# A change to a kernel

A Trainium2 kernel in raw Bass for eight cores. Each change is traced through the code before it is run; then its result is given, and at the end why.

## The inputs

From the reference program:

~~~python
kernel_name = 'mk_seq_preln_d1_jaxref_1024_80472a'
def setup_inputs(seed: int = 0):
    np.random.seed(seed)
    _w = jnp.asarray
    def _L0_attn_setup():
        import jax, jax.numpy as jnp
        import numpy as np
        B, S, D, H, DH, FF = (4, 4096, 1024, 16, 64, 4096)
        EPS = 1e-06
        def _layer_norm(x, g, b):
            m = jnp.mean(x, axis=-1, keepdims=True)
            v = jnp.mean(jnp.square(x - m), axis=-1, keepdims=True)
            return (x - m) * jax.lax.rsqrt(v + 1e-05) * g + b
        key = jax.random.key(seed)
        ks = jax.random.split(key, 8)
        s = 0.02
        return {'src': jax.random.normal(ks[0], (B, S, D), dtype=jnp.float32), 'Wq': jax.random.normal(ks[1], (D, H * DH), dtype=jnp.float32) * s, 'bq': jnp.zeros((H * DH,), jnp.float32), 'Wk': jax.random.normal(ks[2], (D, H * DH), dtype=jnp.float32) * s, 'bk': jnp.zeros((H * DH,), jnp.float32), 'Wv': jax.random.normal(ks[3], (D, H * DH), dtype=jnp.float32) * s, 'bv': jnp.zeros((H * DH,), jnp.float32), 'Wo': jax.random.normal(ks[4], (H * DH, D), dtype=jnp.float32) * s, 'bo': jnp.zeros((D,), jnp.float32), 'W1': jax.random.normal(ks[5], (D, FF), dtype=jnp.float32) * s, 'b1': jnp.zeros((FF,), jnp.float32), 'W2': jax.random.normal(ks[6], (FF, D), dtype=jnp.float32) * s, 'b2': jnp.zeros((D,), jnp.float32), 'g1': jnp.ones((D,), jnp.float32), 'be1': jnp.zeros((D,), jnp.float32), 'g2': jnp.ones((D,), jnp.float32), 'be2': jnp.zeros((D,), jnp.float32)}
    _L0_attn_in = _L0_attn_setup()
    def _L0_ffn_setup():
        import jax, jax.numpy as jnp
        import numpy as np
        R = 64
        key = jax.random.key(seed)
        k1, k2, k3 = jax.random.split(key, 3)
        B, S, D_IN, D_OUT = (8, 4096, 1024, 1024)
        x = jax.random.normal(k1, (B, S, D_IN), dtype=jnp.float32)
        weight = jax.random.normal(k2, (D_OUT, D_IN), dtype=jnp.float32) * (1.0 / np.sqrt(D_IN))
        disha = jax.random.normal(k3, (R, D_OUT), dtype=jnp.float32) * 0.01
        return {'x': x, 'weight': weight, 'disha': disha}
    _L0_ffn_in = _L0_ffn_setup()
    _d = {
        "L0_attn_src": _L0_attn_in["src"],
        "L0_attn_Wq": _L0_attn_in["Wq"],
        "L0_attn_bq": _L0_attn_in["bq"],
        "L0_attn_Wk": _L0_attn_in["Wk"],
        "L0_attn_bk": _L0_attn_in["bk"],
        "L0_attn_Wv": _L0_attn_in["Wv"],
        "L0_attn_bv": _L0_attn_in["bv"],
        "L0_attn_Wo": _L0_attn_in["Wo"],
        "L0_attn_bo": _L0_attn_in["bo"],
        "L0_attn_W1": _L0_attn_in["W1"],
        "L0_attn_b1": _L0_attn_in["b1"],
        "L0_attn_W2": _L0_attn_in["W2"],
        "L0_attn_b2": _L0_attn_in["b2"],
        "L0_attn_g1": _L0_attn_in["g1"],
        "L0_attn_be1": _L0_attn_in["be1"],
        "L0_attn_g2": _L0_attn_in["g2"],
        "L0_attn_be2": _L0_attn_in["be2"],
        "L0_ffn_weight": _L0_ffn_in["weight"],
        "L0_ffn_disha": _L0_ffn_in["disha"],
    }
    _x0 = _d["L0_attn_src"]
    _d["L0_attn_src"] = jax.random.normal(jax.random.fold_in(jax.random.key(seed), 1), (8, 4096, 1024), dtype=_x0.dtype)
    del _x0
    return _d
~~~

## The kernel

This version passes the check below. Parts that the changes do not touch are left out, as marked.

~~~python
import contextlib
import numpy as np
import ml_dtypes
import concourse.bass as bass
import concourse.mybir as mybir
from concourse.bass_utils import run_bass_kernel_spmd
F32 = mybir.dt.float32
BF16 = mybir.dt.bfloat16
U8 = mybir.dt.uint8
AF = mybir.ActivationFunctionType
ALU = mybir.AluOpType
S, D, P, T, H, DH, FF = 4096, 1024, 128, 32, 16, 64, 4096
NCH = D // P
NFCH = FF // P
NSUP = T // 2
NG = T // 4
HALF = 512
EPS_LN = 1e-5
EPS_Z = 1e-6
BF = np.dtype(ml_dtypes.bfloat16)
def build_nc():
# ... lines 22 to 33 left out
    b1_d = nc.dram_tensor("b1c", [P, NFCH], F32, kind="ExternalInput").ap()
# ... lines 35 to 41 left out
    idb_d = nc.dram_tensor("identb", [P, P], BF16, kind="ExternalInput").ap()
    one_d = nc.dram_tensor("onesb", [P, P], BF16, kind="ExternalInput").ap()
    out_d = nc.dram_tensor("out", [S, D], F32, kind="ExternalOutput").ap()
    qt_d = nc.dram_tensor("qt_s", [NSUP, P, 2, NCH, P], BF16, kind="Internal").ap()
# ... lines 46 to 48 left out
    with es:
# ... lines 50 to 53 left out
        def VB(off, n):
            return av[:, off:off + 2 * n].bitcast(BF16)
        def chunks(v):
            return v.rearrange("p (c s) -> p c s", c=NCH)
        w2_v = [VB(2048 * c, D) for c in range(NFCH)]
        REG = [65536 + 16384 * r for r in range(6)]
        w1_v = [chunks(VB(REG[j], NCH * D)) for j in range(4)]
        m_v = chunks(VB(REG[4], NCH * D))
        wf_v = chunks(VB(REG[5], NCH * D))
        wk_v = chunks(VB(REG[1], NCH * D))
        wv_v = chunks(VB(REG[4], NCH * D))
        wq_v = chunks(VB(REG[5], NCH * D))
        wo_v = chunks(VB(REG[2], NCH * D))
        W = 163840
        srcT = [chunks(VB(REG[3], NCH * 512)), chunks(VB(REG[3] + 8192, NCH * 512)),
                chunks(VB(W + 53248, NCH * 512))]
        xbuf = [VF(W, D), VF(W + 4096, D)]
        zf = VF(W + 8192, D)
        kacc = VF(W + 12288, D)
        xbst = VF(W + 16384, D)
        be2b = VF(W + 20480, D)
        kbf = [VB(W + 24576, D), VB(W + 26624, D)]
        vbf = [VB(W + 28672, D), VB(W + 30720, D)]
        srcbf = [VB(W + 32768, D), VB(W + 34816, D)]
        kahi, kalo = srcbf
        qst = [VB(W + 36864 + 4096 * h, 2 * D).rearrange("p (u c s) -> p u c s", u=4, c=4)
               for h in range(2)]
        zq = [VB(2048 * 31, 512), VB(2048 * 31 + 1024, 512)]
        bk1b = VF(W + 45056, D)
        eq = [VB(W + 49152, 512), VB(W + 50176, 512)]
        ebf, ebl = VB(W + 51200, D), VB(W + 20480, D)
        xe = [VF(2048 * (16 + 2 * k), D) for k in range(6)]
        kx = [VB(2048 * 28, D), VB(2048 * 29, D)]
        zf1, ebf1 = VF(2048 * 14, D), VB(2048 * 30, D)
        bkrow, onerow = VF(0, D)[0:1, :], VF(4096, P)[0:1, :]
        slot = [VF(W + 4096 * k, D) for k in range(6)]
        g1b, be1b = VF(W + 24576, D), VF(W + 28672, D)
        bob = VB(W + 57344, D)
        nb = VB(W + 34816, D)
        g2b = VF(W + 36864, D)
        dsh2 = g2b
        x1T = [chunks(VB(W + 45056, NCH * 256)), chunks(VB(W + 40960, NCH * 256))]
        hT = [VB(W + 49152 + 512 * k, 256) for k in range(3)]
        qs = VB(W + 51200, 2 * D).rearrange("p (u c s) -> p u c s", u=2, c=NCH)
        qs1 = VB(W + 20480, 2 * D).rearrange("p (u c s) -> p u c s", u=2, c=NCH)
        nT = chunks(VB(W + 55296, D))
        b2b = VB(W + 32768, D)
        ksb = VB(W + 59392, D).rearrange("p (c s) -> p c s", c=NCH)
# ... lines 102 to 108 stand in the diff
        b1c = VF(o + 512, NFCH)
        mrc = VF(o + 640, 2 * T).rearrange("p (k t) -> p k t", k=2)
        m0c, r0c = VF(o + 640, T), VF(o + 768, T)
        nm0c = VF(o + 896, T)
        bqc, bq1c = VF(o + 1024, NCH), VF(o + 1056, NCH)
        bvc, kscol = VF(o + 1088, NCH), VF(o + 1120, NCH)
        bnst = [VF(o + 1152 + 48 * k, 12).rearrange("p (k n) -> p k n", k=2) for k in range(6)]
        mvu = [VF(o + 1440 + 8 * k, 2) for k in range(2)]
        mvt = [VF(o + 1456 + 8 * k, 2) for k in range(2)]
        mvx = [VF(o + 1472 + 8 * k, 2) for k in range(2)]
        ru = [VF(o + 1488 + 4 * k, 1) for k in range(2)]
        rt = [VF(o + 1496 + 4 * k, 1) for k in range(2)]
        rx = [VF(o + 1504 + 4 * k, 1) for k in range(2)]
        ec, km1, kez, mhc = [VF(o + 1512 + 4 * k, 1) for k in range(4)]
        nc.const_aps.register(F32, EPS_LN, ec[:, 0:1])
        nc.const_aps.register(F32, -1.0, km1[:, 0:1])
        nc.const_aps.register(F32, EPS_Z, kez[:, 0:1])
        psY = es.enter_context(nc.psum_tensor("psY", [P, 2048], F32))
        psH = es.enter_context(nc.psum_tensor("psH", [P, 1024], F32))
        psS = es.enter_context(nc.psum_tensor("psS", [P, 1024], F32))
        psK, psV = psY[:, 0:1024], psY[:, 1024:2048]
        ybank = [psY[:, 512 * k:512 * (k + 1)] for k in range(4)]
# ... lines 131 to 139 left out
        s_id, s_const, s_rows = sema("id_in"), sema("const_in"), sema("rows_in")
# ... lines 141 to 152 left out
        s_out = [sema("out0"), sema("out1")]
# ... lines 154 to 157 left out
        a_src, a_tr, a_ev, a_k, a_v, a_z = (sema("a_src"), sema("a_tr"), sema("a_ev"),
                                            sema("a_k"), sema("a_v"), sema("a_z"))
        a_ke, a_kb, a_vb, a_kv, a_ks, a_xb = (sema("a_ke"), sema("a_kb"), sema("a_vb"),
# ... lines 161 to 169 left out
        b_h, b_g, b_y, b_yd = sema("b_h"), sema("b_g"), sema("b_y"), sema("b_yd")
        b_src, b_bo, b_at, b_t, b_bnt, b_mvt, b_rt = (sema("b_src"), sema("b_bo"), sema("b_at"),
                                                      sema("b_t"), sema("b_bnt"), sema("b_mvt"),
                                                      sema("b_rt"))
        b_gt, b_x1, b_x1b, b_b2, b_tx, b_xT = (sema("b_gt"), sema("b_x1"), sema("b_x1b"),
                                               sema("b_b2"), sema("b_tx"), sema("b_xT"))
        b_den, b_de, b_rc, b_qh = sema("b_den"), sema("b_de"), sema("b_rc"), sema("b_qh")
        b_u, b_bnu, b_mvu, b_ru, b_gu, b_xa = (sema("b_u"), sema("b_bnu"), sema("b_mvu"),
                                               sema("b_ru"), sema("b_gu"), sema("b_xa"))
        b_bnx, b_mvx, b_rx, b_n, b_tn, b_nT, b_wf, b_o = (
            sema("b_bnx"), sema("b_mvx"), sema("b_rx"), sema("b_n"), sema("b_tn"), sema("b_nT"),
            sema("b_wf"), sema("b_o"))
        e_cen, e_tn, e_nT, s_oe = sema("e_cen"), sema("e_tn"), sema("e_nT"), sema("oe_out")
        b_ws, b_et, b_eu, b_ex = sema("b_ws"), sema("b_et"), sema("b_eu"), sema("b_ex")
# ... lines 184 to 189 stand in the diff
                return VF(W + (55296, 34816)[k % 2], HALF)
            return slot[2 * (j % 3) + 1][:, HALF * (k % 2):HALF * (k % 2 + 1)]
        def qbuf(j):
            return qs1 if j == 1 else qs
        def k_bank(t):
            return [psK, psV, psH.ap(), psK][t] if t < 4 else psK
        def v_bank(t):
            return [psV, psH.ap(), psK, psV][t] if t < 4 else psV
        QL = NCH * NG - 10
        q_last = [sbank[0], ybank[2], ybank[3]]
# ... lines 200 to 215 left out
        def k_free(eng, t, done):
            if t >= 6:
                eng.wait_ge(done, t - 1)
            elif t >= 4:
# ... lines 220 to 228 left out
        def sync_a(sy):
            def x_load(t):
# ... lines 231 to 233 left out
                elif t >= 8:
# ... lines 235 to 281 left out
        def pool_a(gp):
            def k_sum(t):
# ... lines 284 to 286 left out
                else:
                    gp.wait_ge(a_ks, t)
                    gp.tensor_tensor(kacc[:, :], kacc[:, :], k_buf(t)[:, :],
                                     ALU.add).then_inc(a_ks, 1)
            def w2_load(c):
                gp.dma_start(w2_v[c][:, :], w2_d[c * P:(c + 1) * P, :]).then_inc(s_w2, 16)
            def w_load(t):
# ... lines 294 to 300 left out
                elif 16 <= t < 24:
# ... lines 302 to 304 left out
                elif 24 <= t < 29:
# ... lines 306 to 308 left out
            for w in range(NCH):
                gp.dma_start(wv_v[:, w, :], wv_d[w * P:(w + 1) * P, :]).then_inc(s_wv[w], 16)
# ... lines 311 to 322 left out
        def q_exp(sc, n):
# ... lines 324 to 327 left out
            sc.activation(eq[n % 2][:, :], q_bank(n), AF.Exp, bias=bqc[:, c:c + 1])
            sc.activation(zq[n % 2][:, :], q_bank(n), AF.Identity,
                          bias=bq1c[:, c:c + 1]).then_inc(a_qe, 1)
# ... lines 331 to 335 left out
        def act_a(sc):
            def rstd(t):
                sc.wait_ge(a_var, t + 1)
                sc.activation(r0c[:, t:t + 1], r0c[:, t:t + 1], AF.Ln, bias=EPS_LN).then_inc(a_ln, 1)
                sc.wait_ge(a_ln, t + 1)
                sc.activation(r0c[:, t:t + 1], r0c[:, t:t + 1], AF.Exp,
                              scale=-0.5).then_inc(a_rstd, 1)
            def k_exp(t):
# ... lines 344 to 346 left out
                elif t >= 2:
                    sc.wait_ge(a_kb, t - 1)
                sc.activation(e_buf(t)[:, :], z_buf(t)[:, :], AF.Exp, bias=-1.0).then_inc(a_ke, 1)
            def v_out(t):
                sc.wait_ge(a_v, t + 1)
                if t >= 2:
                    sc.wait_ge(a_kv, t - 1)
                sc.activation(vbf[t % 2][:, :], v_bank(t), AF.Copy).then_inc(a_vb, 1)
            def evac(t):
# ... lines 356 to 363 stand in the diff
            rstd(0)
            rstd(1)
            evac(0)
            evac(1)
            rstd(2)
            evac(2)
            rstd(3)
# ... lines 371 to 373 left out
            rstd(4)
# ... lines 375 to 377 left out
            rstd(5)
# ... lines 379 to 381 left out
            rstd(6)
            sc.wait_ge(a_mem, 6)
            for t in range(4, T):
                if 5 <= t < T - 2:
                    rstd(t + 2)
# ... lines 387 to 422 left out
        def dve_a(v):
            def stats(t):
                p = t % 2
                x_done(v, t)
                if t >= 2:
                    v.wait_ge(a_var, t - 1)
                v.bn_stats(bnst[p][:, 0, :], x_buf(t)[:, 0:512])
                v.bn_stats(bnst[p][:, 1, :], x_buf(t)[:, 512:1024]).then_inc(a_bn, 1)
                v.wait_ge(a_bn, t + 1)
                v.bn_aggr(mrc[:, :, t], bnst[p][:, :, :]).then_inc(a_var, 1)
            def norm(t):
                if t >= 8:
                    v.wait_ge(s_tr[t % 2], 16 * (t // 2 - 3))
                elif t >= 2:
# ... lines 437 to 440 left out
            def x_be2(t):
                if t == 0:
                    v.wait_ge(s_be2, 16)
                if t >= 9:
                    v.wait_ge(s_xbst, 16 * (t - 8))
                elif t < 8:
                    v.wait_ge(a_src, t + 1)
                v.tensor_tensor(xbst[:, :] if t >= 8 else x_buf(t)[:, :], x_buf(t)[:, :],
                                be2b[:, :], ALU.add).then_inc(a_xb, 1)
            def k_in(t):
                v.wait_ge(a_k, t + 1)
                if t >= 4:
                    v.wait_ge(a_kb, t)
                elif t >= 2:
                    v.wait_ge(a_kb, t - 1)
                elif t == 0:
                    v.wait_ge(a_mem, 6)
                v.tensor_tensor(z_buf(t)[:, :], k_bank(t), bk1b[:, :], ALU.add).then_inc(a_z, 1)
            def k_out(t):
                v.wait_ge(a_ke, t + 1)
                k_free(v, t, a_kv)
                k_free(v, t, a_ks)
                v.scalar_tensor_tensor(k_buf(t)[:, :], e_buf(t)[:, :], 1.0, z_buf(t)[:, :], ALU.min,
                                       ALU.max).then_inc(a_kb, 1)
            v.memset(onerow, 1.0).then_inc(a_one, 1)
            v.memset(ec[:, 0:1], EPS_LN).then_inc(a_mem, 1)
# ... lines 467 to 469 left out
            stats(0)
            norm(0)
            stats(1)
# ... lines 473 to 475 left out
            v.tensor_scalar(bk1b[:, :], psH[:, :], 1.0, None, ALU.add).then_inc(a_mem, 1)
            v.tensor_scalar(bq1c[:, :], bqc[:, :], 1.0, None, ALU.add).then_inc(a_mem, 1)
            stats(2)
            norm(2)
            stats(3)
            norm(3)
            k_in(0)
            k_in(1)
            k_out(0)
            k_in(2)
            k_out(1)
            k_in(3)
            stats(4)
            norm(4)
            k_out(2)
# ... lines 491 to 502 stand in the diff
                for n in q_slots(t)[0]:
                    q_out(v, n)
                if t == T - 2:
                    last_prep(v)
                if t + 3 < T:
                    stats(t + 3)
                if 6 <= t < T - 2:
# ... lines 510 to 518 stand in the diff
                te.wait_ge(a_vb, T)
            elif n >= QL + 3:
                te.wait_ge(a_qe, n - 2)
            elif n >= 2:
                te.wait_ge(a_qe, n - 1)
            elif n == 1:
                te.wait_ge(a_ev, 6)
            for w in range(NCH):
                ii = te.matmul(q_bank(n), wq_v[:, w, c * P:(c + 1) * P], srcT[g % 3][:, w, :],
                               start=(w == 0), stop=(w == NCH - 1))
            ii.then_inc(a_q, 1)
        def kv_sum(te, t):
            te.wait_ge(a_kb, t + 1)
            te.wait_ge(a_vb, t + 1)
            for c in range(NCH):
                ii = te.matmul(psH[:, c * P:(c + 1) * P], vbf[t % 2][:, c * P:(c + 1) * P],
                               k_buf(t)[:, c * P:(c + 1) * P],
                               start=(t == 0 and c in (0, 4)), stop=(t == T - 1 and c in (3, 7)))
            ii.then_inc(a_kv, 1)
        def pe_a(te):
            def src_tr(t):
# ... lines 540 to 542 left out
                else:
                    te.wait_ge(s_id, 16)
                for c in range(NCH):
                    ii = te.transpose(psT[:, c * P:(c + 1) * P],
                                      srcbf[t % 2][:, c * P:(c + 1) * P], identb[:, :])
                ii.then_inc(a_tr, 1)
            def proj(t, ps, wgt, done):
                lo = (t % 4) * P
                for w in range(NCH):
                    for nh in range(2):
                        ii = te.matmul(ps[:, nh * 512:(nh + 1) * 512],
                                       srcT[(t // 4) % 3][:, w, lo:lo + P],
                                       wgt[:, w, nh * 512:(nh + 1) * 512],
                                       start=(w == 0), stop=(w == NCH - 1))
                ii.then_inc(done, 1)
            def part(t, w, ps, wgt, done):
                for nh in range(2):
                    ii = te.matmul(ps[:, nh * 512:(nh + 1) * 512],
# ... lines 561 to 563 left out
                if w == NCH - 1:
                    ii.then_inc(done, 1)
            te.wait_ge(s_bk, 16)
            te.wait_ge(a_one, 1)
            for nh in range(2):
                ii = te.matmul(psH[:, nh * 512:(nh + 1) * 512], onerow,
                               bkrow[:, nh * 512:(nh + 1) * 512], start=True, stop=True)
            ii.then_inc(a_bk, 1)
# ... lines 572 to 596 left out
            proj(3, k_bank(3), wk_v, a_k)
            te.wait_ge(a_z, 3)
            for w in range(NCH):
                te.wait_ge(s_wv[w], 16)
                part(0, w, v_bank(0), wv_v, a_v)
                part(1, w, v_bank(1), wv_v, a_v)
                if w == 3:
                    te.wait_ge(a_z, 4)
                    for u in range(3):
                        part(2, u, v_bank(2), wv_v, a_v)
# ... lines 607 to 615 stand in the diff
            te.wait_ge(a_vb, 3)
            proj(4, psK, wk_v, a_k)
            kv_sum(te, 2)
            te.wait_ge(a_vb, 4)
            proj(4, psV, wv_v, a_v)
            kv_sum(te, 3)
            for t in range(5, T):
                if t >= 6:
# ... lines 624 to 627 left out
                proj(t, psK, wk_v, a_k)
# ... lines 629 to 632 left out
                te.wait_ge(a_vb, t)
                proj(t, psV, wv_v, a_v)
# ... lines 635 to 637 left out
        def x_in(sy, j, sub):
            sy.dma_start(home(j, sub)[:, :], x_d[(2 * j + sub) * P:(2 * j + sub + 1) * P, :]
                         ).then_inc(s_xs[sub], 16)
        def src_norm(sc, j, sub):
            t = 2 * j + sub
            sc.wait_ge(s_xs[sub], 16 * (j + 1))
            sc.activation(home(j, sub)[:, :], home(j, sub)[:, :], AF.Identity,
                          bias=nm0c[:, t:t + 1], scale=r0c[:, t:t + 1]).then_inc(b_src, 1)
        def bo_add(gp, j, sub):
            gp.wait_ge(b_src, 2 * j + sub + 1)
            gp.tensor_tensor(home(j, sub)[:, :], home(j, sub)[:, :], bob[:, :],
                             ALU.add).then_inc(b_bo, 1)
        def attn(te, j, sub, nh, bank):
            for c in range(NCH):
                ii = te.matmul(bank, qbuf(j)[:, sub, c, :],
                               m_v[:, c, nh * HALF:(nh + 1) * HALF], start=(c == 0),
                               stop=(c == NCH - 1))
            ii.then_inc(b_at, 1)
        def t_add(v, j, sub, nh, bank):
            half = home(j, sub)[:, nh * HALF:(nh + 1) * HALF]
            v.wait_ge(b_at, 4 * j + 2 * sub + nh + 1)
            v.wait_ge(b_bo, 2 * j + sub + 1)
            v.tensor_tensor(half, bank, half, ALU.add).then_inc(b_t, 1)
        def t_stats(v, j, sub):
            n = 2 * j + sub + 1
            v.wait_ge(b_t, 2 * n)
            v.bn_stats(bnst[sub][:, 0, :], home(j, sub)[:, 0:512])
            v.bn_stats(bnst[sub][:, 1, :], home(j, sub)[:, 512:1024]).then_inc(b_bnt, 1)
            v.wait_ge(b_bnt, n)
            v.bn_aggr(mvt[sub][:, :], bnst[sub][:, :, :]).then_inc(b_mvt, 1)
        def t_rstd(gp, j, sub):
            gp.wait_ge(b_mvt, 2 * j + sub + 1)
            gp.tensor_scalar(rt[sub][:, :], mvt[sub][:, 1:2], EPS_LN, None,
                             ALU.add).then_inc(b_et, 1)
            gp.wait_ge(b_et, 2 * j + sub + 1)
            gp.tensor_tensor(rt[sub][:, :], rt[sub][:, :], mhc[:, :], ALU.pow).then_inc(b_rt, 1)
        def x1(v, j, sub):
            n, hm = 2 * j + sub + 1, home(j, sub)
# ... lines 676 to 680 left out
            v.scalar_tensor_tensor(hm[:, :], hm[:, :], rt[sub][:, 0:1], be1b[:, :], ALU.mult,
                                   ALU.add).then_inc(b_x1, 1)
        def x1_cast(sc, j, sub):
            sc.wait_ge(b_x1, 2 * j + sub + 1)
# ... lines 685 to 689 left out
            elif 2 * j + sub >= 1:
# ... lines 691 to 693 left out
            sc.activation(nb[:, :], home(j, sub)[:, :], AF.Copy).then_inc(b_x1b, 1)
        def b2_add(gp, j, sub):
            gp.wait_ge(b_x1b, 2 * j + sub + 1)
            gp.wait_ge(b_x1, 2 * j + sub + 1)
            gp.tensor_tensor(home(j, sub)[:, :], home(j, sub)[:, :], b2b[:, :],
                             ALU.add).then_inc(b_b2, 1)
        def x1_turn(sy, j, sub):
            sy.wait_ge(b_x1b, 2 * j + sub + 1)
            sy.wait_ge(b_h, NFCH * (j - 1))
            sy.dma_start_transpose(x1T[j % 2][:, :, sub * P:(sub + 1) * P], nb[:, :]
                                   ).then_inc(s_tx[sub], 16)
        def n_turn(sy, j, sub):
            sy.wait_ge(b_n, 2 * j + sub + 1)
            if 4 * j + 2 * sub > 0:
                sy.wait_ge(b_wf, 4 * j + 2 * sub)
            sy.dma_start_transpose(nT[:, :, :], nb[:, :]).then_inc(s_tn[sub], 16)
        def x1_tr(te, j, sub, bank):
            te.wait_ge(b_x1b, 2 * j + sub + 1)
            for c in range(NCH):
                ii = te.transpose(bank[:, c * P:(c + 1) * P], nb[:, c * P:(c + 1) * P],
                                  identb[:, :])
            ii.then_inc(b_tx, 1)
# ... lines 716 to 723 left out
        def den(te, j, k, bank, done):
            for c in (2 * k, 2 * k + 1):
                lo = 256 * (c % 2)
                ii = te.matmul(bank[:, lo:lo + 256].rearrange("p (u s) -> p u s", u=2),
                               ksb[:, c, :], qbuf(j)[:, :, c, :], start=(c % 2 == 0),
                               stop=(c % 2 == 1))
            ii.then_inc(done, 1)
        def den_out(sc, j, k, bank):
# ... lines 732 to 734 left out
            elif j >= 3:
                sc.wait_ge(s_out[1], 16 * (j - 2))
            sc.activation(ring(j, k), bank, AF.Identity, bias=EPS_Z).then_inc(b_de, 1)
# ... lines 738 to 749 left out
        def u_add(v, j, k):
            half = home(j, k // 2)[:, (k % 2) * HALF:(k % 2 + 1) * HALF]
            v.wait_ge(b_yd, 4 * j + k + 1)
            v.wait_ge(b_b2, 2 * j + k // 2 + 1)
            v.tensor_tensor(half, ybank[k], half, ALU.add).then_inc(b_u, 1)
        def u_stats(v, j, sub):
            n = 2 * j + sub + 1
            v.wait_ge(b_u, 2 * n)
            v.bn_stats(bnst[2 + sub][:, 0, :], home(j, sub)[:, 0:512])
            v.bn_stats(bnst[2 + sub][:, 1, :], home(j, sub)[:, 512:1024]).then_inc(b_bnu, 1)
            v.wait_ge(b_bnu, n)
            v.bn_aggr(mvu[sub][:, :], bnst[2 + sub][:, :, :]).then_inc(b_mvu, 1)
        def u_rstd(gp, j, sub):
            gp.wait_ge(b_mvu, 2 * j + sub + 1)
            gp.tensor_scalar(ru[sub][:, :], mvu[sub][:, 1:2], EPS_LN, None,
                             ALU.add).then_inc(b_eu, 1)
            gp.wait_ge(b_eu, 2 * j + sub + 1)
            gp.tensor_tensor(ru[sub][:, :], ru[sub][:, :], mhc[:, :], ALU.pow).then_inc(b_ru, 1)
        def u_gain(v, j, sub):
# ... lines 769 to 771 left out
            v.wait_ge(b_mvu, 2 * j + sub + 1)
            v.scalar_tensor_tensor(hm[:, :], hm[:, :], mvu[sub][:, 0:1], g2b[:, :], ALU.subtract,
                                   ALU.mult).then_inc(b_gu, 1)
        def xa(v, j, sub):
            n, hm = 2 * j + sub + 1, home(j, sub)
            v.wait_ge(b_gu, n)
            v.wait_ge(b_ru, n)
            v.wait_ge(s_xb, 16 * n)
            v.scalar_tensor_tensor(hm[:, :], hm[:, :], ru[sub][:, 0:1], side(j)[:, :], ALU.mult,
                                   ALU.add).then_inc(b_xa, 1)
# ... lines 782 to 786 left out
        def x_rstd(gp, j, sub):
            gp.wait_ge(b_mvx, 2 * j + sub + 1)
            gp.tensor_scalar(rx[sub][:, :], mvx[sub][:, 1:2], EPS_LN, None,
                             ALU.add).then_inc(b_ex, 1)
# ... lines 791 to 803 left out
        def final(te, j, sub, nh, bank):
            te.wait_ge(s_tn[sub], 16 * (j + 1))
            for c in range(NCH):
                ii = te.matmul(bank, nT[:, c, :], wf_v[:, c, nh * HALF:(nh + 1) * HALF],
                               start=(c == 0), stop=(c == NCH - 1))
            ii.then_inc(b_wf, 1)
        def o_add(v, j, sub, nh, bank):
            half = home(j, sub)[:, nh * HALF:(nh + 1) * HALF]
            v.wait_ge(b_wf, 4 * j + 2 * sub + nh + 1)
            v.tensor_tensor(half, bank, half, ALU.add).then_inc(b_o, 1)
        def o_store(sy, j, sub):
            t = 2 * j + sub
            sy.wait_ge(b_o, 2 * t + 2)
            sy.dma_start(out_d[t * P:(t + 1) * P, :], home(j, sub)[:, :]).then_inc(s_out[sub], 16)
# ... lines 818 to 858 left out
        def pool_f(gp):
# ... lines 860 to 862 left out
            for c in (29, 30):
                gp.dma_start(w2_v[c][:, :], w2_d[c * P:(c + 1) * P, :]).then_inc(s_w2, 16)
# ... lines 865 to 884 left out
            gp.dma_start(w2_v[c][:, :], w2_d[c * P:(c + 1) * P, :]).then_inc(s_w2b, 16)
        def act_f(sc):
# ... lines 887 to 891 left out
            def z_inv(k):
# ... lines 893 to 895 left out
                sc.activation(zring[k % 2], sbank[1], AF.Ln, bias=EPS_Z).then_inc(f_ln, 1)
                sc.wait_ge(f_ln, k + 1)
                sc.activation(zring[k % 2], zring[k % 2], AF.Exp, scale=-1.0).then_inc(f_z, 1)
# ... lines 899 to 921 left out
        def dve_f(v):
            def m_out(j):
                c, nh = j // 2, j % 2
                v.wait_ge(f_m, j + 1)
                v.tensor_copy(m_v[:, c, nh * HALF:(nh + 1) * HALF], mbank[j % 4]).then_inc(f_md, 1)
# ... lines 927 to 940 left out
            for r in range(2):
                x, y = r * DH, (r + 1) * DH
                v.wait_ge(f_kv, r + 1)
                v.tensor_tensor(kzp[x:y, :, x:y], kvp[x:y, :, x:y], ztmp[x:y, :, x:y],
                                ALU.add).then_inc(f_kvz, 1)
# ... lines 946 to 989 left out
            v.scalar_tensor_tensor(nb[:, :], hm[:, :], rt[1][:, 0:1], be1b[:, :], ALU.mult,
                                   ALU.add).then_inc(b_x1b, 1)
# ... lines 992 to 994 left out
            v.tensor_copy(x1T[0][:, :, P:2 * P], chunks(hbf)).then_inc(b_xT, 1)
            q_out(v, QL + 9)
            v.scalar_tensor_tensor(hm[:, :], hm[:, :], rt[1][:, 0:1], be1b[:, :], ALU.mult,
                                   ALU.add).then_inc(b_x1, 1)
        def pe_f(te):
            def m_proj(j):
# ... lines 1001 to 1006 left out
                te.matmul(mbank[j % 4], kvz[:, c * P:(c + 1) * P],
                          wo_v[:, c, nh * HALF:(nh + 1) * HALF], start=True,
# ... lines 1009 to 1016 left out
            def attn_00(nh):
                for c in range(NCH):
# ... lines 1019 to 1023 left out
                    ii = te.matmul(mbank[nh], qs[:, 0, c, :], m_v[:, c, nh * HALF:(nh + 1) * HALF],
                                   start=(c == 0), stop=(c == NCH - 1))
                ii.then_inc(b_at, 1)
# ... lines 1027 to 1031 left out
            for part in sums:
                if part is kbf[1]:
                    te.wait_ge(a_kb, T)
                for nh in range(2):
                    ii = te.matmul(psK[:, nh * 512:(nh + 1) * 512], onesb[:, :],
                                   part[:, nh * 512:(nh + 1) * 512], start=(part is kahi),
                                   stop=(part is kbf[1]))
            ii.then_inc(f_kr, 1)
            kv_sum(te, T - 1)
            te.wait_ge(a_qe, QL)
            for c in range(NCH):
                for part in sums:
                    ii = te.matmul(ps_ks[:, c:c + 1], part[:, c * P:(c + 1) * P], onesb[:, 0:1],
                                   start=(c == 0 and part is kahi),
                                   stop=(c == NCH - 1 and part is kbf[1]))
            ii.then_inc(f_ks, 1)
# ... lines 1048 to 1067 left out
            attn(te, 0, 1, 0, ybank[0])
            attn(te, 0, 1, 1, ybank[1])
# ... lines 1070 to 1076 left out
        def sync_b(sy, i):
# ... lines 1078 to 1086 left out
            else:
                sy.wait_ge(b_xa, 2 * i - 1)
                xb_in(sy, i - 1, 1)
                n_turn(sy, i - 1, 0)
                if i + 1 < NSUP:
                    sy.wait_ge(b_xa, 2 * i)
                    x_in(sy, i + 1, 1)
                n_turn(sy, i - 1, 1)
                if i + 2 < NSUP:
                    sy.wait_ge(b_at, 4 * (i + 2))
                    q_in(sy, i + 2)
# ... lines 1098 to 1104 stand in the diff
                if i >= 1:
# ... lines 1106 to 1113 stand in the diff
                c, lo = h // 2, HALF * (h % 2)
                gp.wait_ge(s_wf[h % 2], 16 * (h // 2 + 1))
                if h == 0:
                    gp.wait_ge(s_dsh, 16)
                gp.tensor_tensor(wf_v[:, c, lo:lo + HALF], zring[h % 2], dsh2[:, lo:lo + HALF],
                                 ALU.add).then_inc(b_ws, 1)
            if i == 0:
                bo_add(gp, 1, 0)
# ... lines 1122 to 1140 left out
            else:
                u_rstd(gp, i - 1, 0)
                u_rstd(gp, i - 1, 1)
                x_rstd(gp, i - 1, 0)
                if i + 1 < NSUP:
                    t_rstd(gp, i + 1, 0)
                x_rstd(gp, i - 1, 1)
                if i + 1 < NSUP:
# ... lines 1149 to 1152 left out
            if i + 2 < NSUP:
                bo_add(gp, i + 2, 0)
        LAST = NSUP - 1
        EARLY = NFCH - len(hL)
        def h_buf(n):
            c = n - NFCH * LAST
            return hL[c - EARLY] if c >= EARLY else hT[n % 3]
        def y_done(n):
            return n + 1 - (n + 1) // NFCH
        def act_b(sc, i):
            pre, post, far = i + 1 < NSUP, i >= 1, i + 2 < NSUP
            for c in range(NFCH):
                n = NFCH * i + c
# ... lines 1166 to 1169 left out
                elif n == 2:
                    sc.wait_ge(a_qt, NCH * NG)
                if n >= 3 and n < NFCH * LAST + EARLY:
                    if c == 2:
                        sc.wait_ge(b_yd, 4 * i)
                    else:
                        sc.wait_ge(b_y, y_done(n - 3))
                sc.activation(h_buf(n)[:, :], hbank[n % 2], AF.Gelu,
                              bias=b1c[:, c:c + 1]).then_inc(b_g, 1)
                if c == 13 and pre and post:
                    src_norm(sc, i + 1, 1)
                if c in (3, 4, 6, 8) and not post:
                    den_out(sc, 1, c // 2 - 1, sbank[0 if c in (3, 6) else 1])
                if c == 1 and not post:
                    src_norm(sc, 1, 1)
                if c == (16 if post else 18) and pre:
                    x1_cast(sc, i + 1, 0)
                if c == 20 and not post:
                    x1_out(sc, 1, 0, sbf[0])
                if c == (20 if post else 22) and far:
                    den_out(sc, i + 2, 0, sbank[0])
                if c == (21 if post else 22) and pre:
                    x1_cast(sc, i + 1, 1)
                if c == (22 if post else 23) and far:
                    den_out(sc, i + 2, 1, sbank[1])
                if c == 25 and not post:
                    x1_out(sc, 1, 1, sbf[1])
                if c == (24 if post else 25) and far:
                    den_out(sc, i + 2, 2, sbank[0])
                if c == (26 if post else 27) and far:
                    den_out(sc, i + 2, 3, sbank[1])
                if c == (28 if post else 30) and far:
                    src_norm(sc, i + 2, 0)
        def dve_b(v, i):
            pre, post, far = i + 1 < NSUP, i >= 1, i + 2 < NSUP
            if post:
# ... lines 1206 to 1210 left out
            if pre:
                t_add(v, i + 1, 0, 0, sbank[0])
                t_add(v, i + 1, 0, 1, sbank[1])
            if post:
# ... lines 1215 to 1219 left out
            if pre:
                t_stats(v, i + 1, 0)
            if post:
                n_norm(v, i - 1, 0)
            if pre:
                x1(v, i + 1, 0)
            if post:
                xa(v, i - 1, 1)
                n_norm(v, i - 1, 1)
                o_add(v, i - 1, 0, 0, sbank[0])
                o_add(v, i - 1, 0, 1, sbank[1])
            if pre:
                t_add(v, i + 1, 1, 0, sbank[0])
# ... lines 1233 to 1239 stand in the diff
                for k in range(4):
                    q_scale(v, i + 2, k)
        def y_step(te, n):
            i, c = n // NFCH, n % NFCH
            te.wait_ge(b_g, n + 1)
            if n == 0:
                te.wait_ge(s_w2, 16 * (NFCH - 1))
                te.wait_ge(a_qe, NCH * NG)
            if n == NFCH - 1:
                te.wait_ge(s_w2b, 16)
            for k in range(2 if n >= NFCH * LAST + EARLY else 4):
                if c == 0 and i >= 1:
                    te.wait_ge(b_u, 4 * (i - 1) + k + 1)
                ii = te.matmul(ybank[k], h_buf(n)[:, (k // 2) * P:(k // 2 + 1) * P],
                               w2_v[c][:, (k % 2) * HALF:(k % 2 + 1) * HALF], start=(c == 0),
                               stop=(c == NFCH - 1))
                if c == NFCH - 1:
                    ii.then_inc(b_yd, 1)
            if c < NFCH - 1:
                ii.then_inc(b_y, 1)
        def pe_b(te, i):
            pre, post, far = i + 1 < NSUP, i >= 1, i + 2 < NSUP
            for c in range(NFCH):
                n = NFCH * i + c
                if c == 0 and i < 2:
                    te.wait_ge(b_xT, 2 * i + 2)
                elif c == 0:
# ... lines 1267 to 1272 left out
                for w in range(NCH):
                    ii = te.matmul(hbank[n % 2], w1_v[c // NCH][:, w, (c % NCH) * P:(c % NCH + 1) * P],
                                   x1T[i % 2][:, w, :], start=(w == 0), stop=(w == NCH - 1))
                ii.then_inc(b_h, 1)
                if n >= 1:
                    y_step(te, n - 1)
                if c in (2, 3, 5, 7) and not post:
                    if c == 2:
                        te.wait_ge(s_q1, 16)
                    elif c >= 5:
                        te.wait_ge(b_de, c // 2 - 1)
                    den(te, 1, c // 2 if c > 2 else 0, sbank[0 if c in (2, 5) else 1], b_den)
                if c == (0 if post else 13) and pre:
# ... lines 1286 to 1288 left out
                if c == (1 if post else 14) and pre:
                    attn(te, i + 1, 0, 1, sbank[1])
                if c == 12 and post:
                    if pre:
                        te.wait_ge(b_t, 4 * (i + 1) + 1)
                    else:
                        te.wait_ge(b_o, 4 * (i - 2) + 3)
                    if i == 1:
                        te.wait_ge(b_ws, 16)
                    final(te, i - 1, 0, 0, sbank[0])
                if c == 13 and post:
                    if pre:
                        te.wait_ge(b_t, 4 * (i + 1) + 2)
                    else:
                        te.wait_ge(b_o, 4 * (i - 2) + 4)
                    final(te, i - 1, 0, 1, sbank[1])
                if c == (14 if post else 15) and pre:
                    if post:
                        te.wait_ge(b_o, 4 * (i - 1) + 1)
                    else:
                        te.wait_ge(b_t, 4 * (i + 1) + 1)
                    attn(te, i + 1, 1, 0, sbank[0])
                if c == (15 if post else 16) and pre:
                    if post:
                        te.wait_ge(b_o, 4 * (i - 1) + 2)
# ... lines 1314 to 1330 stand in the diff
                    x1_tr(te, 1, 0, sbf[0])
                if c == (20 if post else 21) and far:
                    te.wait_ge(s_q, 16 * (i + 2))
                    if post:
                        te.wait_ge(b_o, 4 * (i - 1) + 3)
                    else:
                        te.wait_ge(b_xT, 3)
                    den(te, i + 2, 0, sbank[0], b_den)
                if c == (21 if post else 22) and far:
                    if post:
                        te.wait_ge(b_o, 4 * (i - 1) + 4)
                    else:
                        te.wait_ge(b_t, 4 * (i + 1) + 4)
                    den(te, i + 2, 1, sbank[1], b_den)
                if c == 24 and not post:
                    te.wait_ge(b_de, 6)
                    x1_tr(te, 1, 1, sbf[1])
                if c == (23 if post else 24) and far:
                    te.wait_ge(b_de, 4 * (i + 1) + 1)
                    den(te, i + 2, 2, sbank[0], b_den)
                if c == (25 if post else 26) and far:
                    if post:
                        te.wait_ge(b_de, 4 * (i + 1) + 2)
                    else:
                        te.wait_ge(b_xT, 4)
                    den(te, i + 2, 3, sbank[1], b_den)
        eF = [[psH[:, 0:512], psH[:, 512:1024]], [ybank[0], ybank[1]]]
# ... lines 1358 to 1364 stand in the diff
            sy.wait_ge(s_out[0], 16 * NSUP)
            sy.wait_ge(s_out[1], 16 * NSUP)
# ... lines 1367 to 1380 stand in the diff
            sc.wait_ge(b_o, 4 * LAST + 4)
            sc.dma_start(out_d[(T - 1) * P:T * P, HALF:D], home(LAST, 1)[:, HALF:D]
                         ).then_inc(s_oe, 16)
        def dve_e(v):
            def sums(sub):
                n, hm = 2 * LAST + sub + 1, home(LAST, sub)
                for nh in range(2):
                    u_add(v, LAST, 2 * sub + nh)
                    v.wait_ge(b_u, 4 * LAST + 2 * sub + nh + 1)
                    ii = v.bn_stats(bnst[2 + sub][:, nh, :], hm[:, nh * HALF:(nh + 1) * HALF])
                ii.then_inc(b_bnu, 1)
                v.wait_ge(b_bnu, n)
                v.bn_aggr(mvu[sub][:, :], bnst[2 + sub][:, :, :]).then_inc(b_mvu, 1)
            def centre(sub):
                v.wait_ge(b_mvx, 2 * LAST + sub + 1)
                if sub == 0:
                    v.wait_ge(s_tn[1], 16 * LAST)
                for nh in range(2):
                    v.tensor_scalar(nbL[sub][:, nh * HALF:(nh + 1) * HALF],
                                    home(LAST, sub)[:, nh * HALF:(nh + 1) * HALF],
                                    mvx[sub][:, 0:1], None, ALU.subtract).then_inc(e_cen, 1)
# ... lines 1402 to 1408 stand in the diff
                                           ALU.add).then_inc(b_o, 1)
            for sub in range(2):
                sums(sub)
# ... lines 1412 to 1441 stand in the diff
                        for c in range(4 * nc4, 4 * nc4 + 4):
                            ii = te.matmul(eF[sub][nh], nTL[sub][:, c, :],
                                           wf_v[:, c, nh * HALF:(nh + 1) * HALF],
# ... lines 1445 to 1450 stand in the diff
                sync_a(sy)
                sync_f(sy)
                for i in range(NSUP):
                    sync_b(sy, i)
                sync_e(sy)
            @blk.gpsimd
            def _(gp):
                pool_a(gp)
                pool_f(gp)
                for i in range(NSUP):
# ... lines 1461 to 1463 left out
            def _(sc):
                act_a(sc)
                act_f(sc)
                for i in range(NSUP):
# ... lines 1468 to 1470 left out
            def _(v):
                dve_a(v)
                dve_f(v)
                for i in range(NSUP):
# ... lines 1475 to 1477 left out
            def _(te):
                pe_a(te)
                pe_f(te)
                for i in range(NSUP):
# ... lines 1482 to 1484 left out
def kernel(**inputs):
# ... lines 1486 to 1492 left out
    shared = {
# ... lines 1494 to 1498 left out
        "b1c": cols("L0_attn_b1", NFCH),
# ... lines 1500 to 1502 left out
        "identb": np.eye(P, dtype=np.float32).astype(BF),
# ... lines 1504 to 1514 left out
~~~

## The check

Each version is built for the chip and then run in the instruction-level simulator with its race detector on. The run must end, and the outputs must be finite and agree with the reference within bounds. A version can fail by a data race, a semaphore race, a deadlock, NaN or inf, wrong values, a read of memory that it has not written, or a refusal by the build. The simulator fills memory that was never written with NaN and refuses most reads of bytes that still belong to an earlier tile. The race detector takes semaphore waits and drains, with what follows from them, as order. Queue order serves between TensorE's matmuls and transposes, except in the row-tile case below; on another engine it does not order a compute instruction's write after an earlier compute instruction's read, whatever the distance. It also counts as data races, when nothing orders them, two engines on one PSUM bank and 32-partition quadrant, reads included; two matmuls from different row tiles of one tiling mode into one bank and quadrant; and two Pool instructions in which different Q7 cores both read or both write the same 16 partitions, the cores being counted from each operand's start partition. A wait on an engine's compute instruction covers its earlier compute instructions. Most reads of SBUF or PSUM bytes last written under another tensor's name are refused, padding included.

## Change 1, to the kernel above

~~~diff
--- before.py
+++ after.py
@@ -102,7 +102,7 @@
         kvz = VB(W + 55296, D)
         hL = [VB(b + 512 * k, 256) for b in (W + 45056, W + 51200, W + 57344) for k in range(8)]
         nbL = [nb, b2b]
-        nTL = [nT, chunks(VB(W + 24576, D))]
+        nTL = [chunks(VB(W + 28672, D)), chunks(VB(W + 24576, D))]
         o = W + 61440
         identb = VB(o, P)
         onesb = VB(o + 256, P)
@@ -184,6 +184,8 @@
         def home(j, sub):
             return slot[2 * (j % 3) + sub]
         def side(j):
+            if j == NSUP - 1:
+                return slot[2 * ((j + 1) % 3) + 1]
             return slot[2 * ((j + 2) % 3) + 1]
         def ring(j, k):
             if j == 1:
@@ -356,8 +358,8 @@
                 g, lo = t // 4, (t % 4) * P
                 sc.wait_ge(a_tr, t + 1)
                 sc.activation(srcT[g % 3][:, :, lo:lo + P], chunks(psT), AF.Copy).then_inc(a_ev, 1)
+            sc.dma_start(identb[:, :], idb_d).then_inc(s_id, 16)
             sc.dma_start(bkrow, bkb_d[0:1, :]).then_inc(s_bk, 16)
-            sc.dma_start(identb[:, :], idb_d).then_inc(s_id, 16)
             sc.dma_start(bqc[:, :], bqc_d).then_inc(s_const, 16)
             sc.wait_ge(a_mem, 3)
             sc.activation(rx[0][:, :], ec[:, :], AF.Exp)
@@ -491,12 +493,19 @@
             k_out(3)
             stats(5)
             norm(5)
-            for t in range(4):
-                x_be2(t)
+            k_in(4)
             stats(6)
             norm(6)
-            for t in range(4, T):
-                if 5 <= t < T - 2:
+            k_out(4)
+            x_be2(0)
+            x_be2(1)
+            x_be2(2)
+            x_be2(3)
+            stats(7)
+            x_be2(4)
+            x_be2(5)
+            for t in range(5, T):
+                if t < T - 2:
                     norm(t + 2)
                 k_in(t)
                 k_out(t)
@@ -510,9 +519,9 @@
                     x_be2(t + 2)
                 for n in q_slots(t)[1]:
                     q_out(v, n)
-                if t in (4, 5):
-                    x_be2(2 * t - 4)
-                    x_be2(2 * t - 3)
+                if t == 5:
+                    x_be2(6)
+                    x_be2(7)
         def q_proj(te, n):
             g, c = n // NCH, n % NCH
             if n in (QL + 1, QL + 2):
@@ -607,9 +616,10 @@
                 if w >= 3:
                     part(2, w, v_bank(2), wv_v, a_v)
             src_tr(4)
+            te.wait_ge(a_vb, 1)
+            proj(3, v_bank(3), wv_v, a_v)
             te.wait_ge(a_vb, 2)
             kv_sum(te, 0)
-            proj(3, v_bank(3), wv_v, a_v)
             kv_sum(te, 1)
             src_tr(5)
             te.wait_ge(a_ev, 5)
@@ -1098,7 +1108,8 @@
                 if i + 1 < NSUP:
                     x1_turn(sy, i + 1, 0)
                 o_store(sy, i - 1, 0)
-                o_store(sy, i - 1, 1)
+                if i + 1 < NSUP:
+                    o_store(sy, i - 1, 1)
                 if i + 1 < NSUP:
                     x1_turn(sy, i + 1, 1)
             if i + 2 < NSUP:
@@ -1106,8 +1117,10 @@
                     sy.wait_ge(s_out[0], 16 * i)
                 x_in(sy, i + 2, 0)
                 sy.wait_ge(b_qh, 4 * (i + 2))
+            elif i + 1 < NSUP:
+                sy.wait_ge(s_out[1], 16 * i)
             else:
-                sy.wait_ge(s_out[1], 16 * i)
+                sy.wait_ge(s_out[1], 16 * (i - 1))
             xb_in(sy, i, 0)
         def pool_b(gp, i):
             def w_sum(h):
@@ -1233,7 +1246,7 @@
                 t_add(v, i + 1, 1, 1, sbank[1])
                 t_stats(v, i + 1, 1)
                 x1(v, i + 1, 1)
-            if post:
+            if post and pre:
                 o_add(v, i - 1, 1, 0, sbank[0])
                 o_add(v, i - 1, 1, 1, sbank[1])
             if far:
@@ -1314,17 +1327,11 @@
                     else:
                         te.wait_ge(b_t, 4 * (i + 1) + 2)
                     attn(te, i + 1, 1, 1, sbank[1])
-                if c == 16 and post:
-                    if pre:
-                        te.wait_ge(b_t, 4 * (i + 1) + 3)
-                    else:
-                        te.wait_ge(b_o, 4 * (i - 1) + 1)
+                if c == 16 and post and pre:
+                    te.wait_ge(b_t, 4 * (i + 1) + 3)
                     final(te, i - 1, 1, 0, sbank[0])
-                if c == 17 and post:
-                    if pre:
-                        te.wait_ge(b_t, 4 * (i + 1) + 4)
-                    else:
-                        te.wait_ge(b_o, 4 * (i - 1) + 2)
+                if c == 17 and post and pre:
+                    te.wait_ge(b_t, 4 * (i + 1) + 4)
                     final(te, i - 1, 1, 1, sbank[1])
                 if c == 19 and not post:
                     te.wait_ge(b_t, 4 * (i + 1) + 3)
@@ -1358,7 +1365,12 @@
         def sync_e(sy):
             sy.wait_ge(b_xa, 2 * LAST + 1)
             xb_in(sy, LAST, 1)
-            o_store(sy, LAST, 0)
+            sy.wait_ge(b_o, 4 * LAST)
+            sy.dma_start(out_d[(T - 2) * P:(T - 1) * P, :], home(LAST, 0)[:, :]
+                         ).then_inc(s_out[0], 16)
+            sy.wait_ge(b_o, 4 * LAST + 2)
+            sy.dma_start(out_d[(T - 3) * P:(T - 2) * P, :], home(LAST - 1, 1)[:, :]
+                         ).then_inc(s_out[1], 16)
             sy.wait_ge(b_o, 4 * LAST + 3)
             sy.dma_start(out_d[(T - 1) * P:T * P, 0:HALF], home(LAST, 1)[:, 0:HALF]
                          ).then_inc(s_out[1], 16)
@@ -1367,14 +1379,22 @@
             sy.wait_ge(s_oe, 16)
         def pool_e(gp):
             for sub in range(2):
-                u_rstd(gp, LAST, sub)
                 x_rstd(gp, LAST, sub)
         def act_e(sc):
+            def rstd(sub):
+                n = 2 * LAST + sub + 1
+                sc.wait_ge(b_mvu, n)
+                sc.activation(ru[sub][:, :], mvu[sub][:, 1:2], AF.Ln, bias=EPS_LN).then_inc(b_eu, 1)
+                sc.wait_ge(b_eu, n)
+                sc.activation(ru[sub][:, :], ru[sub][:, :], AF.Exp, scale=-0.5).then_inc(b_ru, 1)
+            sc.wait_ge(b_x1, 2 * LAST + 1)
+            sc.activation(rt[0][:, :], ec[:, :], AF.Exp)
+            rstd(0)
             for sub in range(2):
+                if sub == 1:
+                    rstd(1)
                 for nh in range(2):
                     sc.wait_ge(e_tn, 2 * sub + nh + 1)
-                    if nh == 0:
-                        sc.wait_ge(b_wf, 4 * LAST)
                     sc.activation(nTL[sub][:, 4 * nh:4 * nh + 4, :],
                                   sbf[nh][:, 0:HALF].rearrange("p (c s) -> p c s", c=4),
                                   AF.Copy).then_inc(e_nT, 1)
@@ -1402,7 +1422,7 @@
             def scaled(sub):
                 for nh in range(2):
                     half = home(LAST, sub)[:, nh * HALF:(nh + 1) * HALF]
-                    v.wait_ge(b_wf, 4 * LAST + 2 * sub + nh + 1)
+                    v.wait_ge(b_wf, 4 * LAST - 2 + 4 * sub + nh + 1)
                     if nh == 0:
                         v.wait_ge(b_rx, 2 * LAST + sub + 1)
                     v.scalar_tensor_tensor(half, eF[sub][nh], rx[sub][:, 0:1], half, ALU.mult,
@@ -1412,30 +1432,26 @@
                 u_gain(v, LAST, sub)
                 xa(v, LAST, sub)
                 centre(sub)
-            for sub in range(2):
-                scaled(sub)
+            scaled(0)
+            for nh in range(2):
+                half = home(LAST - 1, 1)[:, nh * HALF:(nh + 1) * HALF]
+                v.wait_ge(b_wf, 4 * LAST + nh + 1)
+                v.tensor_tensor(half, ybank[2 + nh], half, ALU.add).then_inc(b_o, 1)
+            scaled(1)
         def pe_e(te):
-            y_step(te, NFCH * NSUP - 1)
-            for k in (2, 3):
-                for c in range(EARLY, NFCH):
-                    ii = te.matmul(ybank[k], hL[c - EARLY][:, P:2 * P],
-                                   w2_v[c][:, (k % 2) * HALF:(k % 2 + 1) * HALF], start=False,
-                                   stop=(c == NFCH - 1))
-                ii.then_inc(b_yd, 1)
-            for sub in range(2):
+            def turn(sub):
                 for nh in range(2):
                     te.wait_ge(e_cen, 2 * sub + nh + 1)
                     if sub == 1:
                         te.wait_ge(e_nT, nh + 1)
-                    elif nh == 0:
-                        te.wait_ge(b_o, 4 * LAST)
+                    else:
+                        te.wait_ge(b_o, 4 * LAST - 2)
                     for c in range(4):
                         ii = te.transpose(sbf[nh][:, c * P:(c + 1) * P],
                                           nbL[sub][:, nh * HALF + c * P:nh * HALF + (c + 1) * P],
                                           identb[:, :])
                     ii.then_inc(e_tn, 1)
-                if sub == 1:
-                    te.wait_ge(b_u, 4 * LAST + 2)
+            def last(sub):
                 for nc4 in range(2):
                     te.wait_ge(e_nT, 2 * sub + nc4 + 1)
                     for nh in range(2):
@@ -1445,6 +1461,21 @@
                                            start=(c == 0), stop=(c == NCH - 1))
                         if nc4 == 1:
                             ii.then_inc(b_wf, 1)
+            y_step(te, NFCH * NSUP - 1)
+            for k in (2, 3):
+                for c in range(EARLY, NFCH):
+                    ii = te.matmul(ybank[k], hL[c - EARLY][:, P:2 * P],
+                                   w2_v[c][:, (k % 2) * HALF:(k % 2 + 1) * HALF], start=False,
+                                   stop=(c == NFCH - 1))
+                ii.then_inc(b_yd, 1)
+            turn(0)
+            last(0)
+            te.wait_ge(b_u, 4 * LAST + 3)
+            final(te, LAST - 1, 1, 0, ybank[2])
+            turn(1)
+            te.wait_ge(b_u, 4 * LAST + 4)
+            final(te, LAST - 1, 1, 1, ybank[3])
+            last(1)
         with nc.Block("main", no_gpsimd_drain=True) as blk:
             @blk.sync
             def _(sy):
~~~

### Trace

1. Hunks, in diff order.
 - `nTL[0]` moves from `nT` to arena offset W+28672.
 - `side(15)` becomes `slot[2*(16%3)+1]`.
 - In `act_a`, the `identb` DMA goes before the `bkrow` DMA.
 - `dve_a`: k_in(4)/k_out(4) are hoisted, and the loop starts at t=5.
 - `pe_a`: proj(3, V) goes ahead of kv_sum(0), with a new `a_vb` 1 wait.
 - `sync_b`, `dve_b`, `pe_b`: for i=15 the store, o_add and final of tile (14,1) are dropped, and the s_out[1] wait becomes 16*(i-1).
 - `sync_e`: new stores for T-2 and T-3.
 - `pool_e` loses u_rstd; `act_e` gains `rstd` by Ln/Exp.
 - `dve_e`, `pe_e`: final(14,1) runs through ybank[2] and ybank[3], interleaved with turn/last.

2. `nTL[0]` covers W+28672 to W+30720, which is the first half of `be1b`. Is `be1b` still needed? Its printed loop reader is `x1`, last called as x1(15,1) in dve_b(14). ScalarE writes `nTL[0]` after `e_tn` 1. TensorE raises that after `e_cen` 1, which VectorE raises in `centre(0)`, long after that x1. A wait on an engine's compute instruction covers its earlier compute instructions, so this closes. The g1b region under `nTL[1]` is unchanged.

3. The removed `b_wf, 4*LAST` wait in act_e protected `nT` from being overwritten under final(14,1). ScalarE no longer writes `nT`. `nT` spans W+55296..57344; the hL blocks are 45056..49152, 51200..55296 and 57344..61440. None touches it, so final(14,1) in pe_e still finds the data that `s_tn[1]` 16*15 announces.

4. Slots: home(14,1)=slot[5], home(15,*)=slot[0] and slot[1], side(14)=slot[2*(16%3)+1]=slot[3], side(15)=slot[3]. The old side(15) was slot[5], which must now survive. Does xb_in(15,0) overwrite slot[3] while xa(14,1) reads it? In sync_b(15), `n_turn(sy, 14, 1)` waits `b_n` 30 before that. In dve_b, `xa(v, i-1, 1)` precedes `n_norm(v, i-1, 1)`, so b_n 30 covers the read. The older tenant, home(13,1), was stored in sync_b(14), and s_out[1] >= 16*14 was awaited there already (i=14 takes the `elif`, 16*i=224). At i=15 the wait is 16*14 again, so it can be met without store (14,1); 16*15 would have hung. xb_in(15,1) waits b_xa 31. Closed.

5. Count b_wf. Through i=15 the finals are pairs for j=0..13 both subs, plus (14,0): 56+2 = 58 = 4*15-2. Then last(0) gives 59, 60; final(14,1) gives 61, 62; last(1) gives 63, 64. `scaled(0)` waits 58+nh+1 = 59, 60. The new adds wait 60+nh+1 = 61, 62. `scaled(1)` waits 58+4+nh+1 = 63, 64. All agree, and the increments are all TensorE's, in program order. `n_turn(14,1)` waits 4*14+2=58, which exists before pe_e.

6. Count b_o. After dve_b(15): 58. scaled(0): 60; adds: 62; scaled(1): 64. sync_e waits 60 and stores home(15,0) to rows of T-2=30; waits 62 and stores home(14,1) to T-3=29; waits 63 for a half of 31. act_e waits 64. s_out[1]: 14 stores + T-3 + one half = 16, final wait 16*16. s_out[0] also reaches 16. `turn(0)` waits b_o 58, after both o_adds of (14,0) have emptied sbank[0] and sbank[1]. In pe_b(15), c=12 waits 4*13+3=55, supplied by dve_b(14), where post and pre hold.

7. PSUM banks in pe_e.
 - last(0) writes psH. Taking hbank as its printed use by gelu, y_step(511) waited b_g 512, so those reads are over.
 - final to ybank[2] waits b_u 4*15+3, i.e. u_add of k=2 has read it. final to ybank[3] waits +4.
 - last(1) writes ybank[0] and ybank[1], freed at b_u 4*15+2, implied by +3; the deleted explicit wait is covered.
 - VectorE may read ybank[2] while TensorE writes ybank[3]: separate 2 KiB banks, which the Trainium skill's PSUM page permits.
 - turn(1) into sbf[nh] waits e_nT nh+1, the evacuation of the same bank.

8. Is there a cycle in the tail? VectorE runs sums/u_gain/xa/centre for both subs before any `scaled`. xa(15,0) needs b_ru 31 from rstd(0), which needs only b_mvu 31. ScalarE then waits e_tn 1, 2, from turn(0), from centre(0). rstd(1) needs b_mvu 32, which VectorE reaches without TensorE's later work. b_u 63 and 64 come from sums(1), likewise. turn(1) needs centre(1), which needs rstd(1), which needs only turn(0). No cycle.

9. b_eu and b_ru change producer. Pool made 1..30, ScalarE makes 31, 32. Can ScalarE's increment meet b_eu 30 early? b_mvu 31 comes from VectorE after xa(14,1), which waited b_ru 30, which Pool raised after b_eu 30. Ordered. The same chain covers rewriting ru[0] and ru[1]. Ln then Exp at scale -0.5 waits on b_eu between, giving (v+eps)^-0.5. The dummy Exp into rt[0] waits b_x1 31, when x1(15,0), its last reader, is done. `ec` was set at the start.

10. dve_a and pe_a. Moved proj(3, V) writes psV, whose previous tenant v_bank(0)=psV is evacuated by v_out(0): a_vb 1. kv_sum(0) writes psH = v_bank(1): a_vb 2 still precedes it. Good.

11. Is there a cycle through k_in(4) before stats(6)? k_in(4) waits a_k 5; proj(4, K) waits a_ev 5 and a_vb 3. ScalarE's rstd(6) waits a_var 7, now after k_in(4). If v_out(2) or evac(4) stood after rstd(6), this would hang. The nine lines between rstd(3) and rstd(6) are left out. k_out(3) precedes stats(5), so k_exp(0..3) must lie before rstd(5). The lines that evac(3) and k_exp(0..3) leave can fit evac(4) and v_out(0..2). No printed line places them after rstd(6), so no fault is shown.

12. k_out(4) waits a_ke 5, after rstd(6), whose stats(6) is already issued. x_be2 keeps the order 0..7, then 8 at t=6; stats(7) precedes x_be2(4) as before. norm(7) stays at t=5. k_in(4) still waits a_kb 4, so z_buf reuse is ordered. The t=4 trip also dropped `q_slots(4)`; that function is left out, but TensorE's loop starts at 5, consistent with an empty list. The identb swap only changes issue order under separate semaphores.

13. Weighing: counts, slots and banks of the tail agree exactly. The riskiest new access is xb_in(15,0) into slot[3], closed by n_turn's b_n 30. The remaining doubt is the hidden order around rstd(6) and q_slots(4). The forecast is a pass, with deadlock as the alternative.

Verdict before the run: it passes the check (chance of passing: 82 in 100).

### Result

The version passed the check. It also gave the right result on a Trainium2 chip.

## Why change 1 passed

A near version deadlocked:

~~~text
DeadlockException: Deadlock detected!
simulate(): machine quiescent with 5 timeline(s) still parked — deadlock:
  Core 0: ACT waits for DVE, DVE waits for ACT.
  Core 0: ACT is stuck at I-1537 (EventSemaphore, just before kernel.py:341): a_var (Sem165) is 6 and must be >= 7. DVE I-4105 (BNStatsAggregate, kernel.py:434) would add 1, but comes 9 instructions after I-4096, where DVE is stuck; 25 more instructions would add to it.
  Core 0: DVE is stuck at I-4096 (EventSemaphore, just before kernel.py:465): a_ke (Sem174) is 4 and must be >= 5. ACT I-1544 (Activation, kernel.py:351) would add 1, but comes 7 instructions after I-1537, where ACT is stuck; 27 more instructions would add to it.
[cut]
~~~

From that version to this one:

~~~diff
--- before.py
+++ after.py
@@ -495,9 +495,9 @@
             norm(5)
             k_in(4)
+            stats(6)
+            norm(6)
+            k_out(4)
             x_be2(0)
             x_be2(1)
-            k_out(4)
-            stats(6)
-            norm(6)
             x_be2(2)
             x_be2(3)
~~~

The easiest place to break was the hoisted start of `dve_a`. ScalarE runs `rstd(6)`, which waits `a_var` 7, before the exponential that raises `a_ke` to 5. VectorE's `k_out(4)` waits `a_ke` 5, and only `stats(6)` on VectorE raises `a_var` to 7. So `stats(6)` must be issued before `k_out(4)`; this version does so: `k_in(4)`, `stats(6)`, `norm(6)`, `k_out(4)`.

The near version put `k_out(4)` ahead of `stats(6)`. Its message shows both halves of the cycle: ACT stuck with `a_var` 6 needing 7, supplied by BNStatsAggregate I-4105, nine instructions past DVE's stall at I-4096; DVE stuck with `a_ke` 4 needing 5, supplied by ACT I-1544, seven instructions past I-1537. The rule comes from the code and the message: each engine stops at a wait in its own stream, so neither later increment can issue.

`k_in(4)` ahead of `stats(6)` is safe. In the near run DVE had already passed `k_in(4)` while ACT was held at `rstd(6)`. The kernel before the change issued `stats(6)` before its loop, whose first trip was `k_in(4)` and `k_out(4)`.

In the tail, the `b_wf` and `b_o` counts both reach 64, and `side(15)` now names slot[3], leaving home(14,1) in slot[5] intact.

The trace in hindsight. The forecast was right. Step 12 named the deciding order: "k_out(4) waits a_ke 5, after rstd(6), whose stats(6) is already issued". The counts recomputed agree: 58 finals before the tail, then `b_wf` and `b_o` to 64, and 16 stores counted on each of `s_out[0]` and `s_out[1]`.

Step 11 rested on left-out ScalarE lines and fitted `evac(4)` and `v_out(0..2)` into them. The near run settles it: DVE was past `k_in(4)` with ACT at `rstd(6)`, so `a_k` 5, and with it `a_vb` 3, needed nothing later from ACT. Step 12 inferred an empty `q_slots(4)` from TensorE's loop start; the pass shows that dropping that trip does no harm.

To carry over. When a consumer step is hoisted out of a software-pipelined loop, check that every increment of its own engine that the other engine needs before it can feed that step is issued earlier on the same queue; here `stats(6)` before `k_out(4)`, because `rstd(6)` stands before the ScalarE exponential.
